# A change to a kernel

A Trainium2 kernel in raw Bass. Each change is traced through the code before it is run; then its result is given, and at the end why.

## The inputs

From the reference program:

~~~python
kernel_name = 'mk_sandwich_d1_jaxref_r4_343e3b'
_drawn_inputs = setup_inputs
def setup_inputs(seed: int=0):
    np.random.seed(seed)
    _w = jnp.asarray
    def _L0_attn_setup():
        import jax, jax.numpy as jnp
        import numpy as np
        H = 16
        G = 4
        THETA = 10000.0
        def _rope(x, cos, sin):
            x0 = x[..., ::2]
            x1 = x[..., 1::2]
            r0 = x0 * cos - x1 * sin
            r1 = x0 * sin + x1 * cos
            return jnp.stack([r0, r1], axis=-1).reshape(x.shape)
        key = jax.random.key(seed)
        ks = jax.random.split(key, 5)
        B, S, D = (2, 512, 256)
        return {'x': jax.random.normal(ks[0], (B, S, D), jnp.float32), 'Wq': jax.random.normal(ks[1], (D, D), jnp.float32) * 0.02, 'Wk': jax.random.normal(ks[2], (D, D // G), jnp.float32) * 0.02, 'Wv': jax.random.normal(ks[3], (D, D // G), jnp.float32) * 0.02, 'Wo': jax.random.normal(ks[4], (D, D), jnp.float32) * 0.02}
    _L0_attn_in = _L0_attn_setup()
    def _L0_ffn_setup():
        import jax, jax.numpy as jnp
        import numpy as np
        THRESH_FACTOR = 0.7
        def ternary_quantize(w):
            delta = THRESH_FACTOR * jnp.mean(jnp.abs(w))
            return jnp.where(w > delta, 1.0, jnp.where(w < -delta, -1.0, 0.0)).astype(w.dtype)
        key = jax.random.key(seed)
        k1, k2, k3 = jax.random.split(key, 3)
        B, S, D_IN, D_OUT = (8, 1024, 256, 256)
        inp = {'input': jax.random.normal(k1, (B, S, D_IN), dtype=jnp.float32), 'weight': jax.random.normal(k2, (D_OUT, D_IN), dtype=jnp.float32) * (1.0 / np.sqrt(D_IN)), 'alpha': jnp.ones((1,), dtype=jnp.float32), 'bias': jax.random.normal(k3, (D_OUT,), dtype=jnp.float32) * (1.0 / np.sqrt(D_IN))}
        return inp
    _L0_ffn_in = _L0_ffn_setup()
    _d = {'L0_attn_x': _L0_attn_in['x'], 'L0_attn_Wq': _L0_attn_in['Wq'], 'L0_attn_Wk': _L0_attn_in['Wk'], 'L0_attn_Wv': _L0_attn_in['Wv'], 'L0_attn_Wo': _L0_attn_in['Wo'], 'L0_ffn_weight': _L0_ffn_in['weight'], 'L0_ffn_alpha': _L0_ffn_in['alpha'], 'L0_ffn_bias': _L0_ffn_in['bias']}
    _x0 = _d['L0_attn_x']
    _d['L0_attn_x'] = jax.random.normal(jax.random.fold_in(jax.random.key(seed), 1), (8, 1024, 256), dtype=_x0.dtype)
    del _x0
    return _d
def setup_inputs(seed=0):
    import zlib
    import numpy as np
    out = dict(_drawn_inputs(seed))
    spreads = {}
    factors = {'L0_attn_Wq': 3.738, 'L0_attn_Wk': 3.697, 'L0_ffn_bias': 8.0}
    for name, (base, spread) in spreads.items():
        noise = np.random.default_rng([zlib.crc32(name.encode()), seed]).standard_normal(out[name].shape)
        drawn = base * np.exp(spread * noise) if base else spread * noise
        out[name] = jnp.asarray(drawn.astype(out[name].dtype))
    for name, factor in factors.items():
        out[name] = (out[name] * factor).astype(out[name].dtype)
    return out
~~~

## The kernel

This version passes the check below. Parts that the changes do not touch are left out, as marked.

~~~python
import concourse.bass as bass
from concourse import mybir
from contextlib import ExitStack
F32 = mybir.dt.float32
BF16 = mybir.dt.bfloat16
ALU = mybir.AluOpType
ACT = mybir.ActivationFunctionType
AX = mybir.AxisListType
P = 128
B, S, D = 8, 1024, 256
H, HKV = 16, 4
G = H // HKV
HD = D // H
NPAIR = HD // 2
HALF = S // 2
KT = S // P
ST = HALF // P
DT = D // P
EPS = 1e-5
THETA = 10000.0
SCALE = float(D) ** -0.5
THRESH = 0.7
QPARTS = (0, 0, 1, 1, 0, 2)
KPARTS = (0, 1, 0, 1, 2, 0)
NBLK = len(QPARTS)
KROWS = NBLK * HD
MROWS = 2
RING = 3
PSLOTS = 4
LAG = 2
STEPS = HKV * KT
LEAD = 12
TURN = (-LEAD) % KT + 1
LAST = B - 1
NGROUP = 2 * HKV
FOLD = 2 * G * HALF // P
VCOLS = 2 * HD
PRO = {11: [("XT", 0, 0), ("XT", 1, 0)], 12: [("XT", 0, 1), ("XT", 1, 1)],
       13: [("K",)], 17: [("Q", 0, 0)], 18: [("Q", 0, 1)], 20: [("V",)]}
PRO1 = {5: [("Q", 1, 0)], 6: [("Q", 1, 1)]}
PRO1_LEAD = {4 - LEAD: [("Q", 1, 0)], 5 - LEAD: [("Q", 1, 1)]}
EPI = {8: [("WO", 0)], 9: [("WO", 1)],
       19: [("HT", 0), ("HT", 1)], 23: [("FF", 0)], 24: [("FF", 1)]}
X_MOM, A_MOM = (0, 1, 2, 5, 6, 7, 8, 8), (9, 9, 10, 10)
Y_MOM, F_MOM = (13, 14, 15, 16), (26, 28, 29, 30)
INVERT, SCALED = {20: 0, 4: -1}, {25: 0, 7: -1}
X_NORM, A_NORM, Y_NORM, ACT_SPLIT, BIAS, F_NORM = 9, 11, 17, 20, 25, 31
K_ROT, Q_ROT, Q1_ROT = 15, 26, 7
K_SPLIT, Q_SPLIT, Q1_SPLIT = (17, 18, 20, 21), (5, 6, 6, 8, 8, 9), (18, 21, 23, 23, 24, 24)
Q_ROT0, Q_SPLIT0 = 23, (24, 25, 26, 27, 28, 29)
K_SWAP = 14
K_STAGE = 22
Q_LOAD = 10
ROT_OPS = (3, 6, 6)
ROT_ALL = sum(ROT_OPS)
SPLIT_OPS = (4, 6, 6)
SPLIT_ALL = sum(SPLIT_OPS)
SPLIT_ACT = 3 * DT
class Half:
    def __init__(self, b, qc, scores=True, maxima=STEPS, turned=range(1, HKV + 1), pro=None, pro1=None,
                 epi=None, base=0, first=0, steps=STEPS, load_x=None, flush=True):
        self.b, self.qc = b, qc
        self.scores = scores
        self.maxima = maxima
        self.turned = turned
        self.pro = pro
        self.pro1 = pro1
        self.epi = epi
        self.base = base
        self.first = first
        self.steps = range(first, steps)
        self.load_x = load_x
        self.flush = flush
        self.alone = not scores and not maxima
        self.very_first = scores and not flush
        self.group0 = b * NGROUP + qc * HKV
        self.pair0 = b * (NGROUP // 2) + qc * (HKV // 2)
        self.place = {}
        n = 0
        for s in self.steps:
            if scores:
                for j in range(G):
                    self.place["ST", s, j] = n
                    n += 1
            for job in self.jobs(s):
                self.place[job] = n
                n += 1
        self.count = n
    def turns(self, s):
        return s % KT == TURN and s // KT + 1 in self.turned
    def jobs(self, s):
        out = [("MT", s // KT)] if self.turns(s) else []
        if self.pro is not None:
            out += PRO.get(s, [])
        if self.pro1 is not None:
            out += (PRO1 if self.scores else PRO1_LEAD).get(s, [])
        if self.epi is not None:
            out += EPI.get(s, [])
        return out
    def done(self, *job):
        return self.base + self.place[job] + 1
def sandwich_kernel(nc, x, wq, wk, wv, wo, wf, alpha, bias, rope_q, rope_k, out):
    ctx = ExitStack()
    with ctx:
        def sb(name, shape, dt):
            return ctx.enter_context(nc.sbuf_tensor(name, shape, dt))
        def sem(name):
            return ctx.enter_context(nc.semaphore(name))
# ... lines 109 to 131 left out
        inv_dram = nc.dram_tensor("inv_sums_dram", (DT, 2 * G, HALF), F32, kind="Internal").ap()
        attnT = sb("attnT", [P, DT, HALF], F32)
        actT = sb("actT", [P, DT, HALF], F32)
        act_parts = sb("act_parts", [P, 3, DT, HALF], BF16)
        act = sb("act", [P, ST, D], F32)
        res = sb("res", [P, ST, D], F32)
# ... lines 138 to 155 left out
        def stats(name, n):
            return (sb(f"{name}_bn", [P, n, 6], F32), sb(f"{name}_mv", [P, n, 2], F32),
                    sb(f"{name}_nm", [P, n], F32), sb(f"{name}_ve", [P, n], F32),
                    sb(f"{name}_rs", [P, n], F32))
        st_x, st_a, st_y, st_f = stats("sx", KT), stats("sa", ST), stats("sy", ST), stats("sf", ST)
        ring = ctx.enter_context(nc.psum_tensor("ring", [P, RING, 512], F32))
        smax = ctx.enter_context(nc.psum_tensor("smax", [P, 2, 2, 512], F32))
        pv = ctx.enter_context(nc.psum_tensor("pv", [P, 512], F32))
        passed = sem("passed")
        proj_loaded = sem("proj_loaded")
        late_loaded = sem("late_loaded")
        consts = sem("consts")
        w_cols = sem("w_cols")
        w_prep = sem("w_prep")
        abs_done = sem("abs_done")
        x_loaded = sem("x_loaded")
        res_loaded = sem("res_loaded")
        ring_full = sem("ring_full")
        ring_read = sem("ring_read")
        max_full = sem("max_full")
        max_read = sem("max_read")
        max_split = sem("max_split")
        max_loaded = sem("max_loaded")
        pv_step = sem("pv_step")
        heads_read = sem("heads_read")
        heads_moved = sem("heads_moved")
        inverted = sem("inverted")
        inv_stored = sem("inv_stored")
        inv_spread = sem("inv_spread")
        v_ready = sem("v_ready")
        x_mom = sem("x_mom")
        a_mom = sem("a_mom")
        y_mom = sem("y_mom")
        f_mom = sem("f_mom")
        x_norm = sem("x_norm")
        a_norm = sem("a_norm")
        y_norm = sem("y_norm")
        f_norm = sem("f_norm")
        act_split = sem("act_split")
        biased = sem("biased")
        rot_step = sem("rot_step")
        parts_step = sem("parts_step")
        q_loaded = [sem("q_loaded0"), sem("q_loaded1")]
        k_swapped = sem("k_swapped")
        k_staged = sem("k_staged")
        k_loaded = [sem(f"k_loaded{g}") for g in range(HKV)]
        divided = sem("divided")
        stored = sem("stored")
        def schedule(half, eng, prepare=None):
            h = Half(0, 0, scores=False, maxima=0, turned=(), pro=0, flush=False)
            half(h)
            at = h.count
            if prepare:
                prepare(at)
            h = Half(0, 0, scores=False, turned=(0,), base=at, first=-LEAD, steps=0,
                     load_x=1, pro1=0, flush=False)
            half(h)
            at += h.count
            h = Half(0, 0, pro=1, base=at, flush=False)
            half(h)
            at += h.count
            n1 = Half(0, 1, pro1=0, epi=(0, 0)).count
            n0 = Half(0, 0, pro=0, epi=(0, 0)).count
            with eng.Fori(0, B - 2) as b:
                base = b * (n1 + n0) + at
                half(Half(b, 1, pro1=b + 1, epi=(b, 0), base=base, load_x=b + 2))
                half(Half(b + 1, 0, pro=b + 2, epi=(b, 1), base=base + n1))
            at += (B - 2) * (n1 + n0)
            h = Half(B - 2, 1, pro1=LAST, epi=(B - 2, 0), base=at)
            half(h)
            at += h.count
            h = Half(LAST, 0, epi=(B - 2, 1), base=at)
            half(h)
            at += h.count
            h = Half(LAST, 1, epi=(LAST, 0), maxima=STEPS - LEAD, turned=range(1, HKV), base=at)
            half(h)
            at += h.count
            h = Half(B, 0, scores=False, maxima=0, turned=(), epi=(B - 1, 1), base=at)
            half(h)
        def at_least(eng, s, value):
            if not isinstance(value, int) or value > 0:
                eng.wait_ge(s, value)
        def root(eng, st, n, mom, norm, nth):
            _, _, _, ve, rs = st
            eng.wait_ge(mom, (nth + 1) * (2 * n + 2))
            eng.tensor_tensor(rs[:, :], ve[:, :], m_half[:, 0:n], ALU.pow).then_inc(norm, 1)
        def normalise(eng, dst, src, st, n, norm, nth, per):
            _, _, nm, _, rs = st
            eng.wait_ge(norm, RAISED + nth * per + 1)
            eng.sem_inc(passed, 1)
            for t in range(n):
                eng.tensor_scalar(dst[:, t, :], src[:, t, :], nm[:, t:t + 1], rs[:, t:t + 1],
                                  ALU.add, ALU.mult).then_inc(norm, 1)
        def rotate_k(eng, h):
            own, other = rot_in[:, 0, 0, :], rot_in[:, 0, 1, :]
            eng.wait_ge(k_swapped, (h.pro + 1) * 4 * 16)
            at_least(eng, rot_step, h.pro * ROT_ALL)
            eng.tensor_tensor(rot_mul[:, 0, :], own, cs_k[:, 0, :], ALU.mult).then_inc(rot_step, 1)
            eng.tensor_tensor(rot_mul[:, 1, :], other, cs_k[:, 1, :], ALU.mult).then_inc(rot_step, 1)
            eng.wait_ge(rot_step, h.pro * ROT_ALL + 2)
            at_least(eng, parts_step, h.pro * SPLIT_ALL)
            eng.tensor_tensor(rot_out[:, 0, :], rot_mul[:, 0, :], rot_mul[:, 1, :],
                              ALU.add).then_inc(rot_step, 1)
        def rotate_q(eng, h, row, a):
            cs = cs_q[:, :, a * HALF:(a + 1) * HALF]
            even, odd = rot_in[:, 1, 0, :], rot_in[:, 1, 1, :]
            before = row * ROT_ALL + sum(ROT_OPS[:a + 1])
            eng.wait_ge(ring_read, h.done("Q", a, 1))
            eng.wait_ge(rot_step, before)
            eng.tensor_tensor(rot_mul[:, 0, :], even, cs[:, 0, :], ALU.mult).then_inc(rot_step, 1)
            eng.tensor_tensor(rot_mul[:, 1, :], odd, cs[:, 1, :], ALU.mult).then_inc(rot_step, 1)
            eng.tensor_tensor(rot_mul[:, 2, :], even, cs[:, 1, :], ALU.mult).then_inc(rot_step, 1)
            eng.tensor_tensor(rot_mul[:, 3, :], odd, cs[:, 0, :], ALU.mult).then_inc(rot_step, 1)
            eng.wait_ge(rot_step, before + 4)
            eng.wait_ge(parts_step, row * SPLIT_ALL + sum(SPLIT_OPS[:a + 1]))
            eng.tensor_tensor(rot_out[:, 0, :], rot_mul[:, 0, :], rot_mul[:, 1, :],
                              ALU.subtract).then_inc(rot_step, 1)
            eng.tensor_tensor(rot_out[:, 1, :], rot_mul[:, 2, :], rot_mul[:, 3, :],
                              ALU.add).then_inc(rot_step, 1)
        def norm_attention(eng, nth):
            normalise(eng, act, act, st_a, ST, a_norm, nth, ST + 2)
            eng.wait_ge(a_norm, RAISED + nth * (ST + 2) + ST + 1)
            eng.wait_ge(res_loaded, (nth + 1) * 16)
            eng.tensor_tensor(res[:, :, :], res[:, :, :], act[:, :, :], ALU.add).then_inc(a_norm, 1)
        def split_act(eng, h, nth):
            at = nth * SPLIT_ACT
            for dt in range(DT):
                src, dst = actT[:, dt, :], [act_parts[:, m, dt, :] for m in range(3)]
                eng.wait_ge(ring_read, h.done("HT", dt))
                eng.tensor_tensor(src, src, dst[0], ALU.subtract).then_inc(act_split, 1)
                eng.wait_ge(act_split, at + dt * 3 + 1)
                eng.sem_inc(passed, 1)
                eng.tensor_copy(dst[1], src).then_inc(act_split, 1)
                eng.wait_ge(act_split, at + dt * 3 + 2)
                eng.tensor_tensor(dst[2], src, dst[1], ALU.subtract).then_inc(act_split, 1)
        def add_bias(eng, h):
            eng.wait_ge(ring_read, h.done("FF", 1))
            for t in range(ST):
                eng.tensor_tensor(act[:, t, :], act[:, t, :], bias_sb[:, :], ALU.add).then_inc(biased, 1)
        def norm_forward(eng, nth):
            normalise(eng, act, act, st_f, ST, f_norm, nth, ST + 2)
            eng.wait_ge(f_norm, RAISED + nth * (ST + 2) + ST + 1)
            eng.tensor_tensor(res[:, :, :], res[:, :, :], act[:, :, :], ALU.add).then_inc(f_norm, 1)
        def scale_heads(eng, h, pair):
            eng.wait_ge(inv_spread, (h.pair0 + pair + 1) * 16)
            if pair < 0:
                eng.wait_ge(ring_full, h.base)
            elif h.epi is not None:
                eng.wait_ge(ring_full, h.done("WO", 1))
            eng.sem_inc(passed, 1)
            eng.tensor_tensor(attnT[:, pair % DT, :], pairs[:, pair % DT, :], inv_rows[:, pair % DT, :], ALU.mult)\
               .then_inc(divided, 1)
        def roots(eng, h, s):
            if h.pro is not None and s == X_NORM:
                root(eng, st_x, KT, x_mom, x_norm, h.pro)
            if h.epi is not None:
                nth = h.epi[0] * 2 + h.epi[1]
                for at, st, mom, norm in ((A_NORM, st_a, a_mom, a_norm), (Y_NORM, st_y, y_mom, y_norm),
                                          (F_NORM, st_f, f_mom, f_norm)):
                    if s == at:
                        root(eng, st, ST, mom, norm, nth)
        def between(eng, h, s):
            if s in SCALED and (h.scores if SCALED[s] >= 0 else h.flush):
                scale_heads(eng, h, SCALED[s])
            if h.pro is not None:
                if s == X_NORM:
                    normalise(eng, x_in, x_in, st_x, KT, x_norm, h.pro, KT + 1)
                if s == K_ROT:
                    rotate_k(eng, h)
                if s == (Q_ROT0 if h.alone else Q_ROT):
                    rotate_q(eng, h, h.pro, 0)
            if h.pro1 is not None and s == (Q1_ROT if h.scores else 6 - LEAD):
                rotate_q(eng, h, h.pro1, 1)
            if h.epi is not None:
                nth = h.epi[0] * 2 + h.epi[1]
                if s == A_NORM:
                    norm_attention(eng, nth)
                if s == Y_NORM:
                    normalise(eng, act, res, st_y, ST, y_norm, nth, ST + 1)
                if s == ACT_SPLIT:
                    split_act(eng, h, nth)
                if s == BIAS:
                    add_bias(eng, h)
                if s == F_NORM:
                    norm_forward(eng, nth)
        block = ctx.enter_context(nc.Block())
        @block.sync
        def _(eng):
            eng.sem_inc(stored, RAISED)
            eng.dma_start(x_in[:, :, :], x[0, :, :].rearrange("(t p) d -> p t d", p=P)).then_inc(x_loaded, 16)
            for dst, src in ((wk_in, wk), (wq_in, wq), (wv_sb, wv)):
# ... lines 347 to 351 left out
            eng.dma_start(bias_sb[:, :], bias.partition_broadcast(P)).then_inc(late_loaded, 16)
            eng.dma_start(alpha_sb[:, :], alpha.partition_broadcast(P)).then_inc(late_loaded, 16)
            def load_q(b, qc):
                before = b * SPLIT_ALL + sum(SPLIT_OPS[:1 + qc])
                for part, ready in ((0, 1), (1, 4), (2, 6)):
                    eng.wait_ge(parts_step, before + ready)
                    for blk, eo in [(m, eo) for m in range(NBLK) if QPARTS[m] == part for eo in range(2)]:
                        r = blk * HD + eo * NPAIR
                        eng.dma_start(q_rows[r:r + NPAIR, qc, :, :],
                                      q_parts[:, part, eo, qc, :]).then_inc(q_loaded[qc], 16)
            def stage_k(b):
                for g in range(HKV):
                    at_least(eng, k_loaded[g], b * 16)
                eng.sem_inc(passed, 1)
                place_k(b, k_next)
            def swap_k(h):
                eng.wait_ge(ring_read, h.done("K"))
                eng.sem_inc(passed, 1)
                for tile in range(4):
                    own, other = tile * NPAIR * HKV, (tile ^ 1) * NPAIR * HKV
                    eng.dma_start(rot_in[own:own + NPAIR * HKV, 0, 1, :],
                                  rot_in[other:other + NPAIR * HKV, 0, 0, :]).then_inc(k_swapped, 16)
            def place_k(b, dst):
                for part, ready in ((0, 1), (1, 3), (2, 4)):
                    eng.wait_ge(parts_step, b * SPLIT_ALL + ready)
                    for blk, a in [(m, a) for m in range(NBLK) if KPARTS[m] == part for a in range(2)]:
                        eng.dma_start(dst[blk * HD:(blk + 1) * HD, :, a * HALF:(a + 1) * HALF],
                                      k_parts[a * P // 2:(a + 1) * P // 2, part, :]).then_inc(k_staged, 16)
            def take_k(b, g):
                eng.wait_ge(k_staged, (b + 1) * 16 * 2 * NBLK)
                eng.dma_start(k_rows[0:KROWS, g, :], k_next[:, g, :]).then_inc(k_loaded[g], 16)
            def load_res(b, qc):
                eng.wait_ge(stored, RAISED + (b * 2 + qc) * 16)
                eng.dma_start(res[:, :, :], x[bass.ds(b, 1), qc * HALF:(qc + 1) * HALF, :]
                              .rearrange("a (t p) d -> p (a t) d", p=P)).then_inc(res_loaded, 16)
            def move_heads(h, g):
                eng.wait_ge(heads_read, h.group0 + g + 1)
                eng.sem_inc(passed, 1)
                if g % 2 == 0:
                    at_least(eng, divided, h.pair0 + g // 2 - 1)
                    eng.sem_inc(passed, 1)
                r = g % 2 * (P // 2)
                eng.dma_start(pairs[r:r + P // 2, g // 2 % 2, :], heads[0:P:2, g % 2, :])\
                   .then_inc(heads_moved, 16)
                eng.dma_start(sums[r:r + P // 2, g // 2 % 2, :], heads[1:P:VCOLS, g % 2, :])\
                   .then_inc(heads_moved, 16)
            def spread_inverses(h, pair):
                eng.wait_ge(inverted, h.pair0 + pair + 1)
                eng.sem_inc(passed, 1)
                at_least(eng, divided, h.pair0 + pair)
                eng.sem_inc(passed, 1)
                eng.dma_start(inv_dram[pair % DT, :, :].rearrange("j (k n) -> (j k) n", n=FOLD),
                              inv_sums[:, pair % DT, :]).then_inc(inv_stored, 16)
                eng.wait_ge(inv_stored, (h.pair0 + pair + 1) * 16)
                eng.sem_inc(passed, 1)
                eng.dma_start(inv_rows[:, pair % DT, :],
                              inv_dram[pair % DT, :, :].unsqueeze(1).broadcast_to([2 * G, HD, HALF]))\
                   .then_inc(inv_spread, 16)
            def half(h):
                if h.load_x is not None:
                    eng.wait_ge(ring_full, h.base)
                    eng.sem_inc(passed, 1)
                    eng.dma_start(x_in[:, :, :], x[bass.ds(h.load_x, 1), :, :]
                                  .rearrange("a (t p) d -> p (a t) d", p=P)).then_inc(x_loaded, 16)
                if h.epi is not None:
                    load_res(*h.epi)
                if h.scores or h.flush:
                    eng.wait_ge(ring_full, h.base)
                    eng.sem_inc(passed, 1)
                if h.scores and h.qc == 0 and h.flush:
                    take_k(h.b, HKV - 1)
                for s in h.steps:
                    if s % KT == LAG and ((s > LAG and h.scores) or (s == LAG and h.flush)):
                        move_heads(h, s // KT - 1)
                    if s in INVERT and (h.scores if INVERT[s] >= 0 else h.flush):
                        spread_inverses(h, INVERT[s])
                    if s == Q_LOAD and h.scores and h.pro1 is not None:
                        load_q(h.pro1, 0)
                    if s == Q_LOAD and h.scores and h.qc == 0:
                        load_q(h.b, 1)
                    if h.turns(s):
                        nxt = h.qc * HKV + s // KT + 1
                        qc, g = nxt // HKV % 2, nxt % HKV
                        eng.wait_ge(ring_read, h.done("MT", s // KT))
                        eng.dma_start(q_rows[KROWS:KROWS + MROWS, qc, g * G:(g + 1) * G, :],
                                      max_rows[:, nxt % 2, :]).then_inc(max_loaded, 16)
                    if h.scores and h.qc == 1 and s % KT == 0 and s > 0 and h.b is not LAST:
                        eng.wait_ge(ring_full, h.done("ST", s - 1, G - 1))
                        take_k(h.b + 1, s // KT - 1)
                    if h.pro is not None and s == K_SWAP:
# ... lines 442 to 453 left out
                if h.alone and h.pro is not None:
                    load_q(0, 0)
                    eng.wait_ge(k_staged, 16 * 2 * NBLK)
                    for g in range(HKV):
                        eng.sem_inc(k_loaded[g], 16)
            schedule(half, eng)
            eng.wait_ge(stored, RAISED + 2 * B * 16)
        @block.gpsimd
        def _(eng):
            for s in (x_norm, a_norm, y_norm, f_norm):
                eng.sem_inc(s, RAISED)
            eng.memset(ident[:, :], 0.0).then_inc(consts, 1)
            eng.memset(ident_h[:, :], 0.0).then_inc(consts, 1)
# ... lines 467 to 477 left out
            def take_v(h, b, g):
                eng.sem_inc(passed, 1)
                eng.tensor_copy(v_cols[:, g, :, :].rearrange("p k (c v) -> p k c v", v=2)[:, :, :, 0], v_next[:, :, g * HD:(g + 1) * HD])\
                   .then_inc(v_ready, 1)
            def half(h):
                for s in h.steps:
                    if h.scores and h.flush and h.qc == 0 and s == 3:
                        eng.wait_ge(pv_step, h.group0 * KT)
                        take_v(h, h.b, HKV - 1)
                    if h.scores and h.qc == 1 and s % KT == 3 and s > KT and h.b is not LAST:
                        g = s // KT - 1
                        eng.wait_ge(pv_step, (h.group0 + g + 1) * KT)
                        take_v(h, h.b + 1, g)
                    if h.alone and h.pro is not None and s == K_ROT:
                        eng.wait_ge(ring_read, h.done("V"))
                        for g in range(HKV):
                            take_v(h, 0, g)
# ... lines 495 to 497 left out
            def prepare(at):
                eng.wait_ge(proj_loaded, 5 * 16)
                eng.wait_ge(late_loaded, 4 * 16)
            schedule(half, eng, prepare)
        @block.scalar
        def _(eng):
            def prepare(at):
                eng.wait_ge(late_loaded, 4 * 16)
                eng.activation(wf_neg[:, :, :], wf_in[:, :, :], ACT.Abs, accum_out=abs_sum[:, :])\
                   .then_inc(abs_done, 1)
                eng.wait_ge(w_prep, WP_TURNED)
                eng.activation(wfT[:, 0, :], ring[:, 0, 0:D], ACT.Copy).then_inc(abs_done, 1)
                eng.activation(wfT[:, 1, :], ring[:, 0, D:2 * D], ACT.Copy).then_inc(abs_done, 1)
            def move(dst, src):
                eng.activation(dst, src, ACT.Copy).then_inc(ring_read, 1)
            def half(h):
                n = 0
                for s in h.steps:
                    if s % KT == LAG and ((s > LAG and h.scores) or (s == LAG and h.flush)):
                        read_heads(h, s // KT - 1)
                    if h.scores:
                        step = h.group0 * KT + s
                        at_least(eng, pv_step, step - PSLOTS + 1)
                        for j in range(G):
                            eng.wait_ge(ring_full, h.done("ST", s, j))
                            eng.activation(probs[:, s % PSLOTS, j, :], ring[:, n % RING, :], ACT.Exp,
                                           scale=SCALE).then_inc(ring_read, 1)
                            n += 1
                    for job in h.jobs(s):
                        kind, a = job[0], job[1:]
                        src = ring[:, n % RING, :]
                        eng.wait_ge(ring_full, h.done(*job))
                        if kind == "MT":
                            par = (a[0] + 1) % 2
                            at_least(eng, max_loaded, (h.group0 + a[0]) * 16)
                            move(max_rows[:, par, :], src[0:MROWS * G * ST, 0:P // 2].bitcast(BF16))
                        elif kind == "XT":
                            move(xT[:, a[0], a[1] * HALF:(a[1] + 1) * HALF], src)
                        elif kind == "K":
                            at_least(eng, rot_step, (h.pro - 1) * ROT_ALL + 2)
                            move(rot_in[:, 0, 0, :], src)
                        elif kind == "Q":
                            row = h.pro1 if a[0] else h.pro
                            at_least(eng, rot_step, row * ROT_ALL + (7 if a[0] else -2))
                            move(rot_in[:, 1, a[1], :], src)
                        elif kind == "V":
                            at_least(eng, v_ready, h.pro * HKV)
                            move(v_next[:, :, :].rearrange("p t n -> p (t n)"), src)
                        elif kind == "HT":
                            eng.activation(actT[:, a[0], :], src, ACT.Copy)
                            move(act_parts[:, 0, a[0], :], src)
                        elif kind == "WO":
                            eng.wait_ge(f_norm, RAISED + (h.epi[0] * 2 + h.epi[1]) * (ST + 2))
                            move(act[:, 2 * a[0]:2 * a[0] + 2, :].rearrange("p t n -> p (t n)"), src)
                        elif kind == "FF":
                            eng.activation(act[:, 2 * a[0]:2 * a[0] + 2, :].rearrange("p t n -> p (t n)"),
                                           src, ACT.Copy, scale=alpha_sb[:, 0:1]).then_inc(ring_read, 1)
                        n += 1
            def read_heads(h, g):
                nth = h.group0 + g
                eng.wait_ge(pv_step, (nth + 1) * KT)
                at_least(eng, heads_moved, (nth - 1) * 32)
                eng.activation(heads[:, g % 2, :], pv[:, :], ACT.Copy).then_inc(heads_read, 1)
            schedule(half, eng, prepare)
        @block.tensor
        def _(eng):
            eng.wait_ge(consts, CONSTS)
            def prepare(at):
                eng.wait_ge(ring_read, at)
                eng.wait_ge(abs_done, 1)
                eng.matmul(ring[:, 1, 0:1], ones[:, :], abs_sum[:, :], start=True, stop=True)\
                   .then_inc(w_prep, 1)
                eng.wait_ge(w_prep, WP_TURNED - 1)
                for dt in range(DT):
                    for ot in range(DT):
                        mm = eng.transpose(ring[:, 0, dt * D + ot * P:dt * D + (ot + 1) * P],
                                           wf_tern[:, ot, dt * P:(dt + 1) * P], ident[:, :])
                mm.then_inc(w_prep, 1)
                eng.wait_ge(abs_done, 3)
            def maxima(h, g, unit):
                nth = h.group0 + g
                at = h.qc * HKV + g
                qc, kv, row = at // HKV % 2, at % HKV, h.b + at // NGROUP
                if unit == 0:
                    eng.wait_ge(q_loaded[qc], (row + 1) * 16 * 2 * NBLK)
                    eng.wait_ge(k_loaded[kv], (row + 1) * 16)
                at_least(eng, max_read, nth * G * ST + unit - 1)
                j, qt = unit // ST, unit % ST
                for c in range(2):
# ... lines 587 to 590 left out
            def values(h, s):
                step = h.group0 * KT + s
                g, kt = s // KT % HKV, s % KT
                if kt == 0:
                    at_least(eng, heads_read, h.group0 + s // KT)
                    if h.qc == 0:
                        eng.wait_ge(v_ready, h.b * HKV + g + 1)
                if s >= 0:
                    eng.wait_ge(ring_read, h.done("ST", s, G - 1))
                else:
                    eng.wait_ge(ring_read, h.base)
                for j in range(G):
                    mm = eng.matmul(pv[j * VCOLS:(j + 1) * VCOLS, :], v_cols[:, g, kt, :],
# ... lines 604 to 606 left out
            def half(h):
                n = 0
                for s in h.steps:
                    g, kt = s // KT, s % KT
                    mg, mkt = (s + LEAD) // KT, (s + LEAD) % KT
                    for j in range(G):
                        if j == 0 and h.scores and kt == 0:
                            eng.wait_ge(max_loaded, (h.group0 + g + 1) * 16)
                        if h.scores:
                            at_least(eng, ring_read, h.base + (n - RING + 1 if n >= RING else 0))
                            eng.matmul(ring[:, n % RING, :],
                                       k_rows[:, g, kt * P:(kt + 1) * P],
# ... lines 619 to 625 left out
                    for job in h.jobs(s):
                        kind, a = job[0], job[1:]
                        dst = ring[:, n % RING, :]
                        at_least(eng, ring_read, h.base + (n - RING + 1 if n >= RING else 0))
                        if kind == "MT":
                            nth = h.group0 + a[0] + 1
                            par = (a[0] + 1) % 2
                            eng.wait_ge(max_split, (nth + 1) * 2)
# ... lines 634 to 642 left out
                        elif kind == "K":
                            if h.alone:
                                eng.wait_ge(proj_loaded, 5 * 16)
                                eng.wait_ge(w_cols, 4 * DT)
                            eng.wait_ge(ring_read, h.done("XT", 1, 1))
                            for dt in range(DT):
                                for half_of, eo in ((0, 0), (0, 1), (1, 0), (1, 1)):
# ... lines 650 to 660 left out
                        elif kind == "V":
                            for t in range(KT):
                                for dt in range(DT):
                                    mm = eng.matmul(dst[:, t * HKV * HD:(t + 1) * HKV * HD],
                                                    xT[:, dt, t * P:(t + 1) * P], wv_sb[:, dt, :],
                                                    start=(dt == 0), stop=(dt == DT - 1))
                        elif kind == "HT":
                            eng.wait_ge(y_norm, RAISED + (h.epi[0] * 2 + h.epi[1] + 1) * (ST + 1))
                            for t in range(ST):
                                mm = eng.transpose(dst[:, t * P:(t + 1) * P],
                                                   act[:, t, a[0] * P:(a[0] + 1) * P], ident[:, :])
                        elif kind == "WO":
                            eng.wait_ge(divided, (h.epi[0] * 2 + h.epi[1] + 1) * 2)
                            for t in range(2):
                                for dt in range(DT):
                                    mm = eng.matmul(dst[:, t * D:(t + 1) * D],
                                                    attnT[:, dt, (2 * a[0] + t) * P:(2 * a[0] + t + 1) * P],
                                                    wo_sb[:, dt, :], start=(dt == 0), stop=(dt == DT - 1))
                        elif kind == "FF":
                            eng.wait_ge(act_split, (h.epi[0] * 2 + h.epi[1] + 1) * SPLIT_ACT)
                            for t in range(2):
                                for k in range(3 * DT):
                                    m, dt = k // DT, k % DT
                                    mm = eng.matmul(dst[:, t * D:(t + 1) * D],
                                                    act_parts[:, m, dt, (2 * a[0] + t) * P:(2 * a[0] + t + 1) * P],
                                                    wfT[:, dt, :], start=(k == 0), stop=(k == 3 * DT - 1))
                        mm.then_inc(ring_full, 1)
# ... lines 688 to 690 left out
        def _(eng):
            def part_columns():
                eng.wait_ge(proj_loaded, 5 * 16)
                for dt in range(DT):
                    for eo in range(2):
                        eng.tensor_copy(wq_sb[:, dt, eo, :, :],
                                        wq_in[:, dt, :].rearrange("p (h i e) -> p e i h", h=H, e=2)[:, eo])\
                           .then_inc(w_cols, 1)
                        eng.tensor_copy(wk_sb[:, dt, eo, :, :],
                                        wk_in[:, dt, :].rearrange("p (h i e) -> p e i h", h=HKV, e=2)[:, eo])\
                           .then_inc(w_cols, 1)
# ... lines 702 to 717 left out
            def moments(src, st, n, mom, nth, t, tiles):
# ... lines 719 to 722 left out
                if t + tiles == n:
                    eng.wait_ge(mom, at + n)
                    eng.sem_inc(passed, 1)
                    for i in range(n):
                        eng.bn_aggr(mv[:, i, :], bn[:, i, :]).then_inc(mom, 1)
# ... lines 728 to 730 left out
            def split_k(row, i):
                src, dst = rot_out[:, 0, :], [k_parts[:, m, :] for m in range(3)]
                before = row * SPLIT_ALL
                if i == 0:
                    eng.wait_ge(rot_step, row * ROT_ALL + ROT_OPS[0])
                    at_least(eng, k_staged, row * 16 * 2 * NBLK)
                    eng.tensor_copy(dst[0], src).then_inc(parts_step, 1)
                else:
# ... lines 739 to 744 left out
            def split_q(row, a, i):
                src, dst = rot_out[:, :, :], [q_parts[:, m, :, a, :] for m in range(3)]
                before = row * SPLIT_ALL + sum(SPLIT_OPS[:a + 1])
                if i == 0:
                    eng.wait_ge(rot_step, row * ROT_ALL + sum(ROT_OPS[:a + 2]))
                    at_least(eng, q_loaded[a], row * 16 * 2 * NBLK)
                    eng.tensor_copy(dst[0], src).then_inc(parts_step, 1)
                elif i == 3:
                    eng.wait_ge(parts_step, before + 3)
                    eng.tensor_copy(dst[1], src).then_inc(parts_step, 1)
                else:
                    eo = (i - 1) % 3
                    eng.wait_ge(parts_step, before + i - eo)
                    out_ = src if i < 3 else dst[2]
                    eng.tensor_tensor(out_[:, eo, :], src[:, eo, :], dst[i // 3][:, eo, :], ALU.subtract)\
                       .then_inc(parts_step, 1)
            def pieces(s, when):
                return [i for i, at in enumerate(when) if at == s]
            def due(s, when):
                return (when.index(s), when.count(s)) if s in when else None
            def reduce_max(h, g, unit):
                eng.wait_ge(max_full, (h.group0 + g) * G * ST + unit + 1)
                eng.tensor_reduce(row_max[:, g % 2, unit:unit + 1],
                                  smax[:, unit % 2, :, :].rearrange("p c n -> p (c n)"),
                                  AX.X, ALU.max).then_inc(max_read, 1)
            def invert(h, pair):
                eng.wait_ge(heads_moved, (h.pair0 + pair + 1) * 2 * 32)
                eng.reciprocal(inv_sums[:, pair % DT, :], sums[:, pair % DT, :]).then_inc(inverted, 1)
            def split_max(h, g):
                nth, par = h.group0 + g, g % 2
                eng.wait_ge(max_read, (nth + 1) * G * ST)
                if h.scores:
                    eng.wait_ge(ring_full, h.done("MT", g - 3) if g >= 3 else h.base)
                m1, m2 = max_parts[:, par, 0, :], max_parts[:, par, 1, :]
                eng.tensor_copy(m1, row_max[:, par, :]).then_inc(max_split, 1)
                eng.wait_ge(max_split, nth * 2 + 1)
                eng.tensor_tensor(m2, row_max[:, par, :], m1, ALU.subtract).then_inc(max_split, 1)
            def half(h):
                if h.epi is not None:
                    nth_epi = h.epi[0] * 2 + h.epi[1]
                for s in h.steps:
                    g, part = (s + LEAD) // KT, (s + LEAD) % KT
                    if s < h.maxima:
                        if part == 0:
                            at_least(eng, max_split, (h.group0 + g - 1) * 2)
                        reduce_max(h, g, 2 * part)
                        reduce_max(h, g, 2 * part + 1)
                        if part == KT - 1:
                            split_max(h, g)
                    if s in INVERT and (h.scores if INVERT[s] >= 0 else h.flush):
                        invert(h, INVERT[s])
                    if h.pro is not None:
                        if now := due(s, X_MOM):
                            if now[0] == 0:
                                eng.wait_ge(x_loaded, (h.pro + 1) * 16)
                                eng.wait_ge(x_norm, RAISED + h.pro * (KT + 1))
                            moments(x_in, st_x, KT, x_mom, h.pro, *now)
                        if h.alone:
                            between(eng, h, s)
                            if s == X_NORM:
                                part_columns()
                        if s in K_SPLIT:
                            split_k(h.pro, K_SPLIT.index(s))
                        if h.alone and s in Q_SPLIT0:
                            split_q(h.pro, 0, Q_SPLIT0.index(s))
                    if h.pro1 is not None:
                        if h.scores and s in Q_SPLIT:
                            for i in pieces(s, Q_SPLIT):
                                split_q(h.pro1, 0, i)
                        if h.scores and s in Q1_SPLIT:
                            for i in pieces(s, Q1_SPLIT):
                                split_q(h.pro1, 1, i)
                    if h.very_first and s in Q_SPLIT:
                        for i in pieces(s, Q_SPLIT):
                            split_q(0, 1, i)
                    if h.epi is not None:
                        if h.alone:
                            between(eng, h, s)
                        if now := due(s, A_MOM):
                            if now[0] == 0:
                                eng.wait_ge(a_norm, RAISED + nth_epi * (ST + 2))
                            eng.wait_ge(ring_read, h.done("WO", now[0] // 2))
                            moments(act, st_a, ST, a_mom, nth_epi, *now)
                        if now := due(s, Y_MOM):
                            if now[0] == 0:
                                eng.wait_ge(a_norm, RAISED + (nth_epi + 1) * (ST + 2))
                                eng.wait_ge(y_norm, RAISED + nth_epi * (ST + 1))
                            moments(res, st_y, ST, y_mom, nth_epi, *now)
                        if now := due(s, F_MOM):
                            if now[0] == 0:
                                eng.wait_ge(biased, (nth_epi + 1) * ST)
                                eng.wait_ge(f_norm, RAISED + nth_epi * (ST + 2))
                            moments(act, st_f, ST, f_mom, nth_epi, *now)
            schedule(half, eng, prepare)
RAISED = 1
CONSTS = 8
WP_TURNED = 7
def rope_tables():
    import numpy as np
    inv = 1.0 / THETA ** (np.arange(0, D, 2, dtype=np.float32) / np.float32(D))
    ang = np.arange(S, dtype=np.float32)[None, :] * inv.astype(np.float32)[:, None]
    cs = np.stack([np.cos(ang), np.sin(ang)]).astype(np.float32)
    q = cs.reshape(2, H, NPAIR, S).transpose(0, 2, 1, 3).reshape(2, P, S)
    c, sn = (cs[i, :NPAIR].reshape(NPAIR, 2, HALF).transpose(1, 0, 2) for i in range(2))
    k = np.zeros((2, 2, NPAIR, HKV, 2, HALF), np.float32)
    k[:, :, :, :, 0] = c[:, None, :, None]
    k[:, 0, :, :, 1] = -sn[:, :, None]
    k[:, 1, :, :, 1] = sn[:, :, None]
    return np.ascontiguousarray(q), k.reshape(P, 2, HALF)
_INS = ["L0_attn_x", "L0_attn_Wq", "L0_attn_Wk", "L0_attn_Wv", "L0_attn_Wo", "L0_ffn_weight",
        "L0_ffn_alpha", "L0_ffn_bias"]
def kernel(**inputs):
    import numpy as np
    import concourse.bacc as bacc
    from concourse.bass_utils import run_bass_kernel_spmd as run
    nc = bacc.Bacc("TRN2", target_bir_lowering=False, num_devices=1)
    arrays = {f"in_{n}": np.ascontiguousarray(inputs[n]) for n in _INS}
    arrays["rope_q"], arrays["rope_k"] = rope_tables()
    args = [nc.dram_tensor(n, a.shape, F32, kind="ExternalInput").ap() for n, a in arrays.items()]
    out = nc.dram_tensor("out_0", (B, S, D), F32, kind="ExternalOutput").ap()
    sandwich_kernel(nc, *args, out)
    r = run(nc, [arrays], core_ids=[0])
    return r.results[0]["out_0"]
~~~

## The check

Each version is built for the chip and then run in the instruction-level simulator with its race detector on. The run must end, and the outputs must be finite and agree with the reference within bounds. A version can fail by a data race, a semaphore race, a deadlock, NaN or inf, wrong values, a read of memory that it has not written, or a refusal by the build. The simulator fills memory that was never written with NaN and refuses most reads of bytes that still belong to an earlier tile.

## Change 1, to the kernel above

~~~diff
--- before.py
+++ after.py
@@ -43,10 +43,10 @@
        19: [("HT", 0), ("HT", 1)], 23: [("FF", 0)], 24: [("FF", 1)]}
 X_MOM, A_MOM = (0, 1, 2, 5, 6, 7, 8, 8), (9, 9, 10, 10)
 Y_MOM, F_MOM = (13, 14, 15, 16), (26, 28, 29, 30)
-INVERT, SCALED = {20: 0, 4: -1}, {25: 0, 7: -1}
+INVERT, SCALED = {22: 0, 4: -1}, {26: 0, 7: -1}
 X_NORM, A_NORM, Y_NORM, ACT_SPLIT, BIAS, F_NORM = 9, 11, 17, 20, 25, 31
 K_ROT, Q_ROT, Q1_ROT = 15, 26, 7
-K_SPLIT, Q_SPLIT, Q1_SPLIT = (17, 18, 20, 21), (5, 6, 6, 8, 8, 9), (18, 21, 23, 23, 24, 24)
+K_SPLIT, Q_SPLIT, Q1_SPLIT = (17, 18, 21, 22), (5, 6, 6, 8, 8, 9), (18, 21, 23, 23, 24, 24)
 Q_ROT0, Q_SPLIT0 = 23, (24, 25, 26, 27, 28, 29)
 K_SWAP = 14
 K_STAGE = 22
@@ -191,6 +191,7 @@
         a_norm = sem("a_norm")
         y_norm = sem("y_norm")
         f_norm = sem("f_norm")
+        act_part = sem("act_part")
         act_split = sem("act_split")
         biased = sem("biased")
         rot_step = sem("rot_step")
@@ -281,7 +282,7 @@
             at = nth * SPLIT_ACT
             for dt in range(DT):
                 src, dst = actT[:, dt, :], [act_parts[:, m, dt, :] for m in range(3)]
-                eng.wait_ge(ring_read, h.done("HT", dt))
+                eng.wait_ge(act_part, nth + 1)
                 eng.tensor_tensor(src, src, dst[0], ALU.subtract).then_inc(act_split, 1)
                 eng.wait_ge(act_split, at + dt * 3 + 1)
                 eng.sem_inc(passed, 1)
@@ -544,8 +545,7 @@
                             at_least(eng, v_ready, h.pro * HKV)
                             move(v_next[:, :, :].rearrange("p t n -> p (t n)"), src)
                         elif kind == "HT":
-                            eng.activation(actT[:, a[0], :], src, ACT.Copy)
-                            move(act_parts[:, 0, a[0], :], src)
+                            move(actT[:, a[0], :], src)
                         elif kind == "WO":
                             eng.wait_ge(f_norm, RAISED + (h.epi[0] * 2 + h.epi[1]) * (ST + 2))
                             move(act[:, 2 * a[0]:2 * a[0] + 2, :].rearrange("p t n -> p (t n)"), src)
@@ -818,6 +818,9 @@
                         for i in pieces(s, Q_SPLIT):
                             split_q(0, 1, i)
                     if h.epi is not None:
+                        if s == ACT_SPLIT:
+                            eng.wait_ge(ring_read, h.done("HT", 1))
+                            eng.tensor_copy(act_parts[:, 0, :, :], actT[:, :, :]).then_inc(act_part, 1)
                         if h.alone:
                             between(eng, h, s)
                         if now := due(s, A_MOM):
~~~

### Trace

1. The diff in order.
 - `INVERT` 20→22 and `SCALED` 25→26 for pair 0. Touches `inv_sums`, `sums`, `inv_rows`, `attnT` and semaphores `inverted`, `inv_spread`, `divided`.
 - `K_SPLIT` third and fourth pieces 20, 21→21, 22. Touches `k_parts`, `rot_out`, `parts_step`.
 - New semaphore `act_part`.
 - `split_act` waits `act_part >= nth + 1` instead of `ring_read` for `HT`.
 - ScalarE `HT` now writes only `actT`; its write of `act_parts[:, 0]` is gone.
 - VectorE at s = 20 waits `ring_read` for `("HT", 1)`, copies `actT` to `act_parts[:, 0, :, :]`, and increments `act_part`.

2. `INVERT` at 22. VectorE: `eng.wait_ge(heads_moved, (h.pair0 + pair + 1) * 2 * 32)`. Sync moves heads 0 and 1 at s = 10 and 18, both before its own s = 22. In the first scored half this asks for 64, which is four DMAs of 16. Sync then waits `inverted >= pair0 + 1`, which VectorE raises at its s = 22. Can Sync block VectorE first? At s = 21 Sync waits only for `ring_read` of `MT`, which comes from PE and ScalarE at step 21. That needs `max_split` from VectorE at s = 19. No loop.

3. Reuse of `sums[:, 0]`. Could `move_heads` overwrite it before the later reciprocal has read it? The next write is g = 0 in the next half, s = 10, behind `at_least(eng, divided, h.pair0 + g // 2 - 1)`. With pair0' = pair0 + 2 that is `divided >= pair0 + 1`, so pair 0 has been scaled, after its inverse was stored and spread. At s = 26, g = 2 writes slot 1 and needs `divided >= pair0`; pair -1 was scaled at s = 7. Neither wait needs the moved step of the same pair.

4. `SCALED` at 26. GpSimd first does `add_bias` at 25, then `scale_heads` at 26, then `rotate_q` at 26 in the same `between` call. `add_bias` needs `FF` 1, which needs PE at step 24, which needs `act_split` from GpSimd at step 20, already issued. `scale_heads` needs `inv_spread` from Sync at step 22 and `WO` 1 at step 9. The product is next consumed by `WO` at step 8 of the following half through `divided`. For the half without `epi`, `attnT[0]` has no earlier reader. This closes on `eng.wait_ge(ring_full, h.done("WO", 1))` for all later halves.

5. `K_SPLIT`. Pieces fall at 17, 18, 21, 22, still in order on VectorE. The `else` branch of `split_k` is left out, but only its step changes. Consumers: `place_k` waits `parts_step >= b * 16 + 4` at most; `rotate_q` waits `row * 16 + 4` before rewriting `rot_out`. In scored halves `rotate_q` runs at 26 on GpSimd. In the lone first half it runs on VectorE at s = 23, after piece 3 was issued at s = 22, so the same queue does not wait on its own future. If `K_STAGE` = 22 calls `stage_k` in the omitted Sync lines, Sync may wait there for VectorE's piece 3. VectorE's step 22 asks PE for step-22 maxima, and `heads_moved` from Sync's step 18, both reachable. In Sync the inverse work comes before the staging place, and VectorE's `invert` also comes before `split_k`. Do other splits of the same half use the count in between? `Q1_SPLIT` belongs to `pro1` halves (qc = 1) and `K_SPLIT` to `pro` halves (qc = 0). In the very first scored half `split_q(0, 1, i)` runs at 5 to 9, before 17. The sequence of counts is unchanged.

6. Who writes `act_parts[:, 0]` before the first read? Readers are `eng.tensor_tensor(src, src, dst[0], ALU.subtract)` and the `FF` matmuls. The VectorE copy covers both `dt` values, `[P, DT, HALF]` on each side, fp32 SBUF to bf16 SBUF, a legal operand pair. `then_inc(act_part, 1)` is attached to the copy itself, so it fires on completion. The values match: the bf16 rounding of the same fp32 data, and the residue is taken against it.

7. Is `actT` complete at the copy? `eng.wait_ge(ring_read, h.done("HT", 1))`. `move` increments `ring_read` on each ScalarE write. The Trainium skill describes the ScalarE queue as strict FIFO, and the count reaches `done("HT", 1)` only after the increment of `HT` 0 as well, since each job adds one. Both halves of `actT` are covered by the count.

8. In-place subtraction against the copy. Could GpSimd change `actT` while VectorE reads it? `eng.wait_ge(act_part, nth + 1)` precedes the subtract for each `dt`. Counting: halves with `epi` run (0,0), (0,1), …, (6,0), (6,1), (7,0), (7,1), giving nth = 0 to 15. Each makes exactly one increment: the first trip needs 1, a middle one such as (3,1) needs 8, the last needs 16. Can a later increment satisfy an earlier wait wrongly? Increment nth + 2 needs the next `HT`, which follows `FF` of nth, which needs `act_split` of nth. So the value cannot run ahead.

9. WAR on `act_parts[:, 0]` and `actT`. The PE reads plane 0 in `FF` nth - 1. ScalarE waits `ring_full` for `FF` 1 before draining it, and later issues `HT` nth; VectorE waits on the `ring_read` of that. So PE read → ScalarE → VectorE write is chained. The ScalarE rewrite of `actT` follows `FF`, which waited `act_split >= (nth + 1) * SPLIT_ACT`, itself after `act_part` and so after VectorE's read. Planes 1 and 2, written on GpSimd, inherit the same chain through `act_part`.

10. Does removing the GpSimd wait on `HT` lose another ordering? `act_part` implies `ring_read` at `HT` 1, which is stronger than the old first wait. `add_bias` keeps its own `ring_read` wait before touching `act`.

11. Deadlock at the new VectorE wait. At s = 20 VectorE first does `reduce_max` for g = 4, units 0 and 1, and then waits for `HT`. PE issues `HT` in the jobs of step 19, before step-20 maxima. `HT` needs `y_norm`, from GpSimd at 17, fed by VectorE moments at 13 to 16: all earlier. ScalarE's step 19 needs `pv_step >= step - 3` and the `ring_full` of its own jobs; nothing from VectorE's step 20. The step-20 maxima need `q_loaded` from Sync's s = 10 and `k_loaded`, with splits done at 5 to 9 or in the previous half. Neither needs GpSimd's `split_act`. ScalarE's `V` at 20 needs `v_ready >= pro * 4`, raised at s = 3. In `half(LAST, 1)`, `maxima` is 20, so s = 20 has no reduction at all. The body of PE `maxima` is partly left out, but its printed waits agree.

12. The lone last half: VectorE runs `between` itself. The copy stands ahead of `if h.alone: between(eng, h, s)`, so `act_part` = 16 comes from an earlier instruction on the same queue, and the wait covers the same-engine read after write. The lone first half has `epi` None and skips the copy.

13. Neighbours on VectorE outside the lone last half: before the copy come `split_q`/`split_k`, after it moments; none shares `actT` or `act_parts`. Both operands of the copy start at partition 0. One more semaphore remains small against the 256 on the core, of which some are reserved.

14. Weighing. No fault survived. The riskiest new access is VectorE's write of `act_parts[:, 0, :, :]` after the previous `FF` and before GpSimd's subtract. It is closed by `eng.wait_ge(ring_read, h.done("HT", 1))` on one side and `eng.wait_ge(act_part, nth + 1)` on the other. The remaining doubt is in the left-out lines. The forecast is a pass.

Verdict before the run: it passes the check (chance of passing: 91 in 100).

### Result

The version failed with a semaphore race.

~~~text
SemaphoreRace: Activation (I-4045) waits for semaphore $117 heads_moved >= 1952, which can be met by SP (I-655) (incremented it to 1936), SP (I-656) (incremented it to 1952) and also by SP (I-661) (incremented it to 1968), SP (I-662) (incremented it to 1984): on hardware the wait may pass after either.
~~~

## Trying a fix

Activation's wait for `heads_moved >= 1952` is `read_heads` for nth 62, in `half(LAST, 1)` at s = 26: (62 - 1) * 32. SP (I-655, I-656) are the counted moves of group 60; SP (I-661, I-662), reaching 1968 and 1984, move group 61. `heads_read` orders group 61's move after no completion of group 60's. Formerly Sync waited for `inverted` at s = 20, hence for 1984, before its `max_loaded` DMA at s = 21; PE waits for that at s = 24, so Activation came later than every increment. `INVERT` at 22 puts the wait behind that DMA. Other scored halves retain VectorE's s = 23 reductions and `max_read`; this one stops at `maxima` 20. The repair can order each move after the earlier moves' completion. A wait in `move_heads` does so for every group and keeps 22; `INVERT` at 21 would only restore the accidental chain.

~~~diff
--- before.py
+++ after.py
@@ -388,4 +388,6 @@
             def move_heads(h, g):
                 eng.wait_ge(heads_read, h.group0 + g + 1)
+                eng.sem_inc(passed, 1)
+                at_least(eng, heads_moved, (h.group0 + g) * 32)
                 eng.sem_inc(passed, 1)
                 if g % 2 == 0:
~~~

Before group 61 moves, Sync now waits for 61 * 32 = 1952, so the increments to 1968 and 1984 follow the counted ones. Only Sync's DMAs raise `heads_moved`, and exactly `(h.group0 + g) * 32` has been issued by then, so the wait is unambiguous and cannot deadlock; group 0 skips it. The remaining risk is another ordering that the s = 20 position supplied in the last half. The printed `divided` and `inv_spread` waits keep their own chains. Chance of passing: 88 in 100.

The patched version passed the check.

The run confirms that the added wait on `heads_moved` removes the race while `INVERT` 22 and `SCALED` 26 stay; the patched version was not run on a chip. The patch cures the fault. It rules out the overlap of an odd group's move with that of the even group before it in every half, also where `max_read` already put the wait in `read_heads` after both moves. An even group's move already came after the previous one, through `inverted`. That the `max_read` chain covers the other halves rests partly on the left-out lines 619 to 625, since no printed line of the PE's `half` calls `maxima`.

## Why change 1 failed

The deciding rule is in the message, and the Trainium skill's DMA page states the same: two in-flight DMAs on one semaphore can meet a wait before the first has landed. Before the change only the `max_loaded` chain protected this wait of `read_heads`, at s = 26 of the last scored half. A chip could then overwrite `heads[:, 0, :]` while group 60 is still being read (not run).

The trace in hindsight. Steps 1 to 3 fell short, and step 14's "No fault survived" is false. Step 1 left `heads_moved`, on which `invert` waits, out of the semaphores that the `INVERT` move touches. What steps 2 and 3 state holds, but they stopped too early. Step 2 recounted `eng.wait_ge(heads_moved, (h.pair0 + pair + 1) * 2 * 32)` and tested only for deadlock; step 3 tested only the reuse of `sums`. Neither visited the other waiter, `at_least(eng, heads_moved, (nth - 1) * 32)` in `read_heads`, nor asked what else depended on Sync having waited for `inverted` before s = 21.

It was assumed that moving `INVERT` matters only to the inverse's own buffers. The printed code shows otherwise: `TURN` is 5 and `half(LAST, 1)` has `turned=range(1, HKV)`, so its last turn falls at s = 21, between the old place and the new one.

Step 11 even noted that `half(LAST, 1)` has `maxima` 20 and no reduction at s = 20, but drew only a deadlock conclusion. Steps 7 to 9 on `act_part` hold: the patched version keeps that code.

To carry over. When a wait moves to a later step on a queue that issues DMAs, list what the queue signals between the old and new place, and recheck every partial-count wait on a DMA semaphore shared by moves in flight, especially in the last trip, where other chains end early.
